# A change to a kernel

A Trainium2 kernel in raw Bass. Each change is traced through the code before it is run; then its result is given, and at the end why.

## The inputs

From the reference program:

~~~python
kernel_name = 'mk_seq_postln_d1_jaxref_r8_a4a2a6'
~~~

The reference program's inputs, by name, type and shape:

~~~text
L0_attn_x: float32 [8, 256, 128]
L0_attn_q_w: float32 [16, 64, 128]
L0_attn_q_b: float32 [16, 1, 64]
L0_attn_k_w: float32 [16, 64, 128]
L0_attn_k_b: float32 [16, 1, 64]
L0_attn_v_w: float32 [16, 64, 128]
L0_attn_v_b: float32 [16, 1, 64]
L0_attn_l_w: float32 [128, 1024]
L0_attn_l_b: float32 [1, 128]
L0_ffn_Wqkv: float32 [6, 128, 3072]
L0_ffn_q_scale: float32 [6, 64]
L0_ffn_k_scale: float32 [6, 64]
L0_ffn_Wo: float32 [6, 1024, 128]
L0_ffn_ln_g: float32 [6, 128]
L0_ffn_ln_b: float32 [6, 128]
L0_ffn_W1: float32 [6, 128, 682]
L0_ffn_b1: float32 [6, 682]
L0_ffn_W2: float32 [6, 341, 128]
L0_ffn_b2: float32 [6, 128]
~~~

## The kernel

This version passes the check below. Parts that the changes do not touch are left out, as marked.

~~~python
from contextlib import ExitStack
import numpy as np
import concourse.bass as bass
from concourse import mybir
F32 = mybir.dt.float32
BF16 = mybir.dt.bfloat16
I32 = mybir.dt.int32
ALU = mybir.AluOpType
ACT = mybir.ActivationFunctionType
AX = mybir.AxisListType
PARTS = 128
BATCHES, TOKENS, DIM = 8, 256, 128
HEADS, HEAD = 16, 64
INNER = HEADS * HEAD
PAIRS = HEADS // 2
LAYERS = 6
WINDOW = 32
TILES = TOKENS // PARTS
GROUPS = 4
PER_GROUP = HEADS // GROUPS
FF = int(DIM * 4 * 2 / 3)
FF_CHUNKS = [(0, 128), (128, 128), (256, FF - 256)]
UNITS = LAYERS * BATCHES
RING = 2 * BATCHES
EPS = 1e-5
RSQRT_BITS = 0x5F3759DF
QK_SCALE = 8.0
MASKED = -1e30
# ... lines 29 to 52 left out
    def __init__(self, n, par, count):
        self.n, self.par, self.count = n, par, count
        self.static = isinstance(n, int)
        self.live = not self.static or 0 <= n < count
    def back(self):
        return Unit(self.n - 1, 1 - self.par, self.count)
def lag(unit, s, k):
    return (unit, s - k) if s >= k else (unit.back(), s - k + 8)
def need(eng, sem, value):
    if not isinstance(value, int) or value > 0:
        eng.wait_ge(sem, value)
def over_units(eng, iteration, count, first, last):
    def at(i, par):
        iteration(Unit(i + 1, 1 - par, count), Unit(i, par, count), Unit(i - 1, 1 - par, count))
    for i in range(-1, first):
        at(i, i % 2)
    with eng.Fori(first, last, 2) as r:
        at(r, first % 2)
        at(r + 1, 1 - first % 2)
    for i in range(last, count + 2):
        at(i, i % 2)
def postln_kernel(nc, x, q_w, q_b, k_w, k_b, v_w, v_b, l_w, l_b, Wqkv, q_scale, k_scale, Wo,
# ... lines 75 to 77 left out
    with ctx:
        def sb(name, shape, dt=F32):
            return ctx.enter_context(nc.sbuf_tensor(name, shape, dt))
        def sem(name):
            return ctx.enter_context(nc.semaphore(name))
        psA = [ctx.enter_context(nc.psum_tensor(f"psA{i}", [PARTS, 512], F32)) for i in range(2)]
        psS = [ctx.enter_context(nc.psum_tensor(f"psS{i}", [PARTS, 512], F32)) for i in range(2)]
        psT = [ctx.enter_context(nc.psum_tensor(f"psT{i}", [PARTS, 512], F32)) for i in range(2)]
        psX = ctx.enter_context(nc.psum_tensor("psX", [PARTS, 512], F32))
        psC = ctx.enter_context(nc.psum_tensor("psC", [PARTS, 512], F32))
# ... lines 88 to 99 left out
        QB, KB, LB = 0, PAIRS, 2 * PAIRS
        LNG = LB + 1
# ... lines 102 to 107 left out
        X = sb("X", [PARTS, RING * TOKENS])
        x1 = sb("x1", [PARTS, BATCHES * TOKENS])
        arena = sb("arena", [PARTS, 8192])
        taken = [0]
        def part(columns, view=None, **sizes):
            ap = arena[:, taken[0]:taken[0] + columns]
            taken[0] += columns
            return ap.rearrange(view, **sizes) if view else ap
        wT = part(4 * INNER, "p (m n) -> p m n", m=4)
        xraw = part(BATCHES * TOKENS, "p (t d) -> p t d", d=DIM)
        raw_l = part(INNER, "p (c n) -> p c n", n=PARTS)
        vb = part(INNER)
# ... lines 120 to 123 left out
        PT = [part(512) for _ in range(2)]
        gate, hid = (part(3 * TOKENS, "p (c t) -> p c t", c=3) for _ in range(2))
        Sc = part(HEADS * WINDOW, "p (h k) -> p h k", k=WINDOW)[0:WINDOW]
        xn, xg = part(TOKENS), part(TOKENS)
        xs1 = [sb(f"xs1_{i}", [PARTS, TOKENS]) for i in range(2)]
        xs = [sb(f"xs{i}", [PARTS, TOKENS]) for i in range(2)]
        qT = [sb(f"qT{i}", [PARTS, PAIRS, TOKENS]) for i in range(2)]
        kT = [sb(f"kT{i}", [PARTS, PAIRS, TOKENS]) for i in range(2)]
        V = sb("V", [PARTS, 2, TILES, HEADS, HEAD])
        Vc_all = sb("Vc", [PARTS, 2 * HEADS * HEAD])
        Vc = Vc_all[0:WINDOW, :].rearrange("p (a h e) -> p a h e", a=2, e=HEAD)
        scales = Vc_all[:, 0:LAYERS * 4 * HEAD].rearrange("p (l j d) -> p l j d", l=LAYERS, j=4)
        cT = [sb(f"cT{i}", [PARTS, PAIRS, TOKENS]) for i in range(2)]
        n2 = [sb(f"n2{i}", [PARTS, 16]) for i in range(2)]
        rn = [sb(f"rn{i}", [PARTS, 16]) for i in range(2)]
        E = [sb(f"E{i}", [PARTS, 512]) for i in range(4)]
        mx = [sb(f"mx{i}", [PARTS, PER_GROUP]) for i in range(2)]
        nm = [sb(f"nm{i}", [PARTS, PER_GROUP]) for i in range(4)]
        sums = [sb(f"sums{i}", [PARTS, PER_GROUP]) for i in range(4)]
        corner_sums = sb("corner_sums", [WINDOW, PER_GROUP])
        rinv = [sb(f"rinv{i}", [PARTS, 4]) for i in range(4)]
        Vs = [sb(f"Vs{i}", [PARTS, 2, HEAD]) for i in range(4)]
        mc = sb("mc", [WINDOW, HEADS])
        Ec = [sb(f"Ec{i}", [WINDOW, 128]) for i in range(2)]
        PcT = [sb(f"PcT{i}", [WINDOW, 128]) for i in range(2)]
        xr = [sb(f"xr{i}", [PARTS, TOKENS]) for i in range(2)]
        xsh = [sb(f"xsh{i}", [PARTS, TOKENS]) for i in range(2)]
        csq = sb("csq", [PARTS, TOKENS])
        rstd = sb("rstd", [PARTS, TOKENS])
        var = sb("var", [PARTS, 16])
        rdev = sb("rdev", [PARTS, 16])
        guess = [sb(f"guess{i}", [PARTS, 16]) for i in range(2)]
        def quarters(t):
            return [t[:, 2 * k:2 * k + 2, :].rearrange("p c t -> p (c t)") for k in range(4)]
        y, y_squares, y_dev, yn, yo = (quarters(t) for t in (qT[0], kT[1], cT[0], qT[1], kT[0]))
        centred_y, spread_y = psS + psT, psA + [psX, psC]
        x_in = sem("x_in")
        raw_in = [sem(f"raw_in{i}") for i in range(4)]
        ident_in = sem("ident_in")
        const_in = sem("const_in")
        bias_in = sem("bias_in")
        param_in = sem("param_in")
        scale_in = sem("scale_in")
        wqkv_in = sem("wqkv_in")
# ... lines 168 to 172 left out
        sp_passed = sem("sp_passed")
        pool_passed = sem("pool_passed")
        act_passed = sem("act_passed")
        halves_ready = sem("halves_ready")
# ... lines 177 to 207 left out
        guarded = sem("guarded")
# ... lines 209 to 232 left out
        wo_done = sem("wo_done")
        resid = sem("resid")
        xsh_ready = sem("xsh_ready")
# ... lines 236 to 238 left out
        eps_added = sem("eps_added")
        rdev_done = sem("rdev_done")
        spread = sem("spread")
# ... lines 242 to 256 left out
        y_rdev = sem("y_rdev")
# ... lines 258 to 262 left out
        def bank1(s, j):
            return (psS, psT)[s % 2][j]
        def use_s(s):
            return s + 2 * (s > 3)
        CORNER_USE = 4
        def chunk_of(g, k):
            return 4 * (g // 2) + g % 2 + 2 * k
        def head_of(g, j):
            return 2 * PER_GROUP * (g // 2) + 2 * j + g % 2
        def table(layer, tile, which):
            return bass.ds(((layer * TILES + tile) * 4 + which) * HEAD, HEAD)
        def layer_of(n):
            if isinstance(n, int):
                return n // BATCHES
            return nc.s_assert_within(n >> 3, 0, LAYERS - 1, skip_runtime_bounds_check_because="a unit's number is under UNITS")
        def slot(u, first=0, count=TOKENS):
            return bass.ds((u & (RING - 1)) * TOKENS + first, count)
        def heads8(ap):
            return ap.rearrange("p (h d) -> p h d", d=HEAD)
        block = ctx.enter_context(nc.Block())
        @block.sync
        def _(sp):
# ... lines 285 to 291 left out
            for at, src in ((QB, q_b.rearrange("(c a) o p -> c (a o p)", a=2)), (KB, k_b.rearrange("(c a) o p -> c (a o p)", a=2)),
                            (LB, l_b), (LNG, ln_g), (LNB, ln_b), (B2, b2)):
                sp.dma_start(rows[at:at + src.shape[0], :], src).then_inc(param_in, 16)
            for c, (off, m) in enumerate(FF_CHUNKS):
                for k in range(2):
                    at = B1 + (3 * k + c) * LAYERS
                    sp.dma_start(rows[at:at + LAYERS, 0:m], b1[:, k * FF + off:k * FF + off + m]).then_inc(param_in, 16)
            sp.dma_start(vb[:, :], v_b.rearrange("h o p -> (o h p)").partition_broadcast(PARTS)).then_inc(bias_in, 16)
            for dst, src in ((mean, mean_d), (centre, centre_d), (band, band_d), (corner, corner_d), (rotary, rotary_d)):
# ... lines 301 to 308 left out
            def load_wqkv(layer):
                sp.dma_start(wqkv[:, bass.ds((layer & 1) * (3 * INNER), 3 * INNER)], Wqkv[bass.ds(layer, 1)].rearrange("o d n -> d (o n)")).then_inc(wqkv_in, 16)
            def load_wo(layer):
                heads = Wo[bass.ds(layer, 1)].rearrange("o (g a r p) d -> a p (o g) r d", g=GROUPS, a=2, r=2)
                for k in range(2):
                    for r in range(2):
                        sp.dma_start(wo[64 * k:64 * k + 64, r:PAIRS:2, :], heads[k][:, :, r, :]).then_inc(wo_in, 16)
            def load_w1(layer):
                sp.dma_start(w1[:, :], W1[bass.ds(layer, 1)].rearrange("o d n -> d (o n)")).then_inc(w1_in, 16)
            def load_w2(layer):
                sp.dma_start(w2[:, 0:2, :], W2[bass.ds(layer, 1), 0:256, :].rearrange("o (c p) d -> p (o c) d", p=PARTS)).then_inc(w2_in, 16)
                sp.dma_start(w2[0:FF - 256, 2, :], W2[bass.ds(layer, 1), 256:FF, :].rearrange("o p d -> p (o d)")).then_inc(w2_in, 16)
# ... lines 321 to 324 left out
            def corner_values(u):
                sp.wait_ge(v_stored, 4 * u + 2)
                sp.sem_inc(sp_passed, 1)
                need(sp, pv_done, 8 * u - 3)
                sp.sem_inc(sp_passed, 1)
                sp.dma_start(Vc[:, bass.ds(u & 1, 1)], V[PARTS - WINDOW:PARTS, bass.ds(u & 1, 1), 0]).then_inc(vc_in, 16)
# ... lines 331 to 336 left out
            def next_layer(layer, units, two_ahead):
                sp.wait_ge(wo_done, layer * BATCHES)
                sp.sem_inc(sp_passed, 1)
                load_wo(layer)
# ... lines 341 to 363 left out
        def _(pool):
            nc.gpsimd.memset(rows[:, :], 0.0).then_inc(cleared, 1)
            pool.wait_ge(const_in, 16 * 5)
            pool.wait_ge(scale_in, 16 * 6)
            rot = rotary[:, :].rearrange("p (t n) -> p t n", t=TILES)
            tab = tables[:, :].rearrange("p (l t n) -> p l t n", l=LAYERS, t=TILES)
            for layer in range(LAYERS):
                for tile in range(TILES):
                    nc.gpsimd.tensor_tensor(tab[:, layer, tile, :], rot[:, tile, :],
                                            scales[:, layer].rearrange("p a d -> p (a d)"), ALU.mult).then_inc(tables_ready, 1)
            def rsqrt(dst, src, t):
                pool.sem_inc(pool_passed, 1)
                nc.gpsimd.tensor_scalar(dst.bitcast(I32), src.bitcast(I32), -0.5, float(RSQRT_BITS), ALU.mult, ALU.add)
                for _ in range(3):
                    pool.drain()
                    nc.gpsimd.tensor_tensor(t, dst, dst, ALU.mult)
                    pool.drain()
                    nc.gpsimd.tensor_tensor(t, t, src, ALU.mult)
                    pool.drain()
                    nc.gpsimd.tensor_scalar(t, t, -0.5, 1.5, ALU.mult, ALU.add)
                    pool.drain()
                    last = nc.gpsimd.tensor_tensor(dst, dst, t, ALU.mult)
                return last
            def first_attention(a, b, c):
                if c.live:
                    pool.wait_ge(eps1, c.n + 1)
                    rsqrt(rdev[:, 0:2], var[:, 0:2], guess[0][:, 0:2]).then_inc(rdev1, 1)
            over_units(pool, first_attention, BATCHES, 2, BATCHES - 2)
            def iteration(a, b, c):
                for s in range(8):
                    if c.live and s == 5:
                        pool.wait_ge(eps_added, c.n + 1)
                        need(pool, spread, c.n)
                        rsqrt(rdev[:, 0:2], var[:, 0:2], guess[0][:, 0:2]).then_inc(rdev_done, 1)
                    if a.live:
                        pool.wait_ge(sin_done, 8 * a.n + s + 1)
                        nc.gpsimd.tensor_tensor(qs[s % 4][:, :], qs[s % 4][:, :], qc[s % 2][:, :], ALU.add).then_inc(added, 1)
                    if a.live and s % 2:
                        k = (s // 2) % 2
                        pool.wait_ge(guarded, 4 * a.n + s // 2 + 1)
                        rsqrt(rn[k][:, :], n2[k][:, :], guess[1][:, :])
                        pool.drain()
                        for j in range(2):
                            t = qs[(s - 1 + j) % 4]
                            nc.gpsimd.tensor_tensor(heads8(t[:, :]), heads8(t[:, :]), rn[k][:, 8 * j:8 * j + 8].unsqueeze(2).to_broadcast([PARTS, 8, HEAD]),
                                                    ALU.mult).then_inc(rotated, 1)
            pool.wait_ge(tables_ready, LAYERS * TILES)
            over_units(pool, iteration, UNITS, FIRST, LAST)
            pool.wait_ge(y_eps, 1)
            rsqrt(rdev[:, :], var[:, :], guess[0][:, :]).then_inc(y_rdev, 1)
        @block.tensor
        def _(pe):
            pe.wait_ge(ident_in, 16)
            for n in range(12):
                if n < 4:
                    pe.wait_ge(x_in, 16)
                elif n % 2 == 0:
                    pe.wait_ge(raw_in[(n - 4) // 2], 16)
                need(pe, turned_out, n - 1)
                for j in range(4):
                    src = xraw[:, 4 * n + j, :] if n < 4 else raw[(n - 4) // 2][:, 4 * (n % 2) + j, :]
                    mm = nc.tensor.transpose(psT[n % 2][:, 128 * j:128 * j + 128], src, ident[:, :])
                mm.then_inc(turned, 1)
            pe.wait_ge(param_in, 16 * 12)
            pe.wait_ge(turned_out, 11)
            nc.tensor.transpose(psT[0][:, 0:128], rows[:, :], ident[:, :]).then_inc(turned, 1)
            pe.wait_ge(turned_out, 13)
            def variances(bank, at, tiles, squares=csq):
                for t in range(tiles):
                    mm = nc.tensor.matmul(bank[:, at + t:at + t + 1], squares[:, 128 * t:128 * t + 128], mean[:, 0:1], start=True, stop=True)
                return mm
            def spread_out(bank, at, tiles, first=0):
                for t in range(tiles):
                    mm = nc.tensor.matmul(bank[:, at + 128 * t:at + 128 * t + 128], rdev[:, first + t:first + t + 1].to_broadcast([PARTS, PARTS]), ident[:, :], start=True, stop=True)
                return mm
            def first_attention(a, b, c):
                for s in range(8):
                    if b.live:
                        for j in range(2):
                            need(pe, exp1, 4 * (8 * b.n + s - 2) + 2 * j + 2)
                            if j == 0:
                                pe.wait_ge(qk1_stored, 8 * b.n + s + 1)
                            for t in range(2):
                                mm = nc.tensor.matmul(bank1(s, j)[:, 256 * t:256 * t + 256], kT[b.par][64 * j:64 * j + 64, s, 128 * t:128 * t + 128],
# ... lines 448 to 475 left out
                    if c.live and s == 2:
                        pe.wait_ge(resid1, c.n + 1)
                        nc.tensor.matmul(psC[:, 0:256], centre[:, :], xr[c.par][:, :], start=True, stop=True).then_inc(centred1, 1)
                    if c.live and s == 3:
                        pe.wait_ge(csq1, c.n + 1)
                        variances(psC, 256, 2).then_inc(var1, 1)
                    if c.live and s == 5:
                        pe.wait_ge(rdev1, c.n + 1)
                        spread_out(psC, 256, 2).then_inc(spread1, 1)
            pe.wait_ge(const_in, 16 * 5)
            over_units(pe, first_attention, BATCHES, 2, BATCHES - 2)
            def free_scores(b, k):
                u, k = (b.n, k - 2) if k >= 2 else (b.n - 1, k + 8)
                if CORNER_USE <= k < CORNER_USE + 2:
                    need(pe, corner_stored, 2 * u + k - CORNER_USE + 1)
                else:
                    need(pe, exped, 8 * u + (k if k < CORNER_USE else k - 2) + 1)
            def free_turn(kinds):
                for s_, unit, slot in kinds:
                    if unit.live:
                        need(pe, s_, 8 * unit.n + slot + 1)
            def iteration(a, b, c):
                for s in range(8):
# ... lines 499 to 503 left out
                    def turn_weights():
                        pe.wait_ge(weighted, 8 * bp2.n + sb2 + 1)
                        free_turn([(a_stored, ap1, sa1)] + ([(p_stored, bp4, sb4)] if b.static else []))
                        for j in range(PER_GROUP):
                            mm = nc.tensor.transpose(psT[s % 2][:, 128 * j:128 * j + 128], E[sb2 % 4][:, 128 * j:128 * j + 128], ident[:, :])
                        mm.then_inc(p_turned, 1)
# ... lines 510 to 521 left out
                    if b.live:
# ... lines 523 to 525 left out
                        if s < 4:
                            pe.wait_ge(a_stored, 8 * b.n + (2 if g < 2 else 4))
                        nc.tensor.matmul(psS[k][:, :], ident_h[:, :], band_h[:, :, :].rearrange("p h k -> p (h k)"), start=True, stop=False, skip_group_check=True)
                        for j in range(PER_GROUP):
# ... lines 530 to 545 left out
                    if c.live and s == 5:
                        pe.wait_ge(csq_done, c.n + 1)
                        variances(psC, 256, 2).then_inc(var_done, 1)
                    if a.live and s % 2:
                        w = s // 2
# ... lines 551 to 583 left out
            def feed_forward(a, c, c1, s):
                if c1.live and s == 0:
                    off, m = FF_CHUNKS[2]
                    need(pe, v_stored, 4 * a.n if not a.static else 4 * min(a.n, UNITS))
                    nc.tensor.matmul(psA[1][0:m, 0:256], w1[:, FF + off:FF + off + m], xg[:, :], start=True, stop=True)
                    nc.tensor.matmul(psA[1][0:m, 256:512], w1[:, off:off + m], xg[:, :], start=True, stop=True).then_inc(gates_done, 1)
                if c1.live and s == 1:
                    pe.wait_ge(gate_stored, 2 * c1.n + 1)
                    for k in range(2):
                        mm = nc.tensor.matmul(psC[:, 256 * k:256 * k + 256], w1[:, 128 * k:128 * k + 128], xg[:, :], start=True, stop=True)
                    mm.then_inc(a_done, 1)
                if c1.live and s == 2:
# ... lines 596 to 607 left out
                    pe.wait_ge(wo_in, (layer_of(c.n) + 1) * 64)
                    need(pe, hid_done, 2 * c.n)
                if s == 2 or s == 3:
                    for h in range(4 * (s - 2), 4 * (s - 2) + 4):
                        mm = nc.tensor.matmul(psC[:, 0:256], wo[:, h, :], cT[c.par][:, h, :], start=h == 0, stop=h == PAIRS - 1)
                if s == 3:
                    mm.then_inc(wo_done, 1)
                if s == 4:
                    pe.wait_ge(xsh_ready, c.n + 1)
                    nc.tensor.matmul(psC[:, 0:256], centre[:, :], xsh[c.par][:, :], start=True, stop=True).then_inc(centred, 1)
                if s == 6:
                    pe.wait_ge(rdev_done, c.n + 1)
                    spread_out(psC, 256, 2).then_inc(spread, 1)
                if s == 7:
                    pe.wait_ge(xg_done, c.n + 1)
                    pe.wait_ge(w1_in, (layer_of(c.n) + 1) * 16)
                    for k in range(2):
                        mm = nc.tensor.matmul(psC[:, 256 * k:256 * k + 256], w1[:, FF + 128 * k:FF + 128 * k + 128], xg[:, :], start=True, stop=True)
                    mm.then_inc(gates_done, 1)
            pe.wait_ge(x_written, BATCHES)
            pe.wait_ge(halves_ready, 7)
            over_units(pe, iteration, UNITS, FIRST, LAST)
            for k in range(4):
                pe.wait_ge(y_ready, k + 1)
                nc.tensor.matmul(centred_y[k][:, :], centre[:, :], y[k], start=True, stop=True).then_inc(y_centred, 1)
            for k in range(4):
                pe.wait_ge(y_sq, k + 1)
                variances(psC, 4 * k, 4, y_squares[k]).then_inc(y_var, 1)
            pe.wait_ge(y_rdev, 1)
            for k in range(4):
                spread_out(spread_y[k], 0, 4, 4 * k).then_inc(y_spread, 1)
            for k in range(4):
                pe.wait_ge(y_normed, k + 1)
# ... lines 641 to 644 left out
        def _(act):
            for n in range(12):
                act.wait_ge(turned, n + 1)
                dst = X[:, BATCHES * TOKENS + 512 * n:BATCHES * TOKENS + 512 * n + 512] if n < 4 else wT[:, (n - 4) // 2, 512 * (n % 2):512 * (n % 2) + 512]
                nc.scalar.copy(dst, psT[n % 2][:, :]).then_inc(turned_out, 1)
            act.wait_ge(turned, 13)
            nc.scalar.copy(cols[:, :], psT[0][:, 0:128]).then_inc(turned_out, 1)
            act.wait_ge(turned_out, 13)
            def first_attention(a, b, c):
                for s in range(8):
# ... lines 655 to 660 left out
                    if ub.live and ub is not b or (ub.live and s):
                        act.wait_ge(pv1, 2 * (8 * ub.n + sb_) + 2)
                        need(act, wl_done, ub.n - 1)
                        nc.scalar.copy(cT[ub.par][:, sb_, :], psX[:, 0:256]).then_inc(ctx1, 1)
                    if b.live:
                        for j in range(2):
# ... lines 667 to 672 left out
                    if c.live and s == 2:
                        act.wait_ge(centred1, c.n + 1)
                        need(act, var1, c.n)
                        nc.scalar.activation(csq[:, 0:256], psC[:, 0:256], ACT.Square).then_inc(csq1, 1)
                    if c.live and s == 6:
                        act.wait_ge(spread1, c.n + 1)
                        need(act, x_written, c.n)
                        nc.scalar.copy(rstd[:, 0:256], psC[:, 256:512]).then_inc(rstd1, 1)
            over_units(act, first_attention, BATCHES, 2, BATCHES - 2)
            def feed_forward(c, c1, s):
                if c1.live and s == 0:
                    act.wait_ge(gates_done, 2 * c1.n + 1)
                    act.sem_inc(act_passed, 1)
                    need(act, hid_done, 2 * c1.n)
                    act.sem_inc(act_passed, 1)
                    for k in range(2):
                        ins = nc.scalar.activation(gate[:, k, :], psC[:, 256 * k:256 * k + 256], ACT.Identity, bias=cols[:, bass.ds(layer_of(c1.n) + B1 + (3 + k) * LAYERS, 1)])
                    ins.then_inc(gate_stored, 1)
                if c1.live and s == 1:
                    m = FF_CHUNKS[2][1]
                    act.wait_ge(gates_done, 2 * c1.n + 2)
                    act.sem_inc(act_passed, 1)
                    need(act, w2_done, c1.n)
                    act.sem_inc(act_passed, 1)
                    nc.scalar.activation(gate[0:m, 2, :], psA[1][0:m, 0:256], ACT.Identity, bias=cols[0:m, bass.ds(layer_of(c1.n) + B1 + 5 * LAYERS, 1)])
                    nc.scalar.activation(hid[0:m, 2, :], psA[1][0:m, 256:512], ACT.Identity, bias=cols[0:m, bass.ds(layer_of(c1.n) + B1 + 2 * LAYERS, 1)]).then_inc(gate_stored, 1)
            def iteration(a, b, c):
                for s in range(8):
                    feed_forward(c, c.back(), s)
                    if b.live and s == 4:
                        need(act, corner_shifted, 4 * b.n)
                        for r in range(2):
                            act.wait_ge(corner_maxed, 2 * b.n + r + 1)
                            nc.scalar.copy(Sc[:, PAIRS * r:PAIRS * r + PAIRS, :].rearrange("p h k -> p (h k)"), psS[r][0:WINDOW, 0:256]).then_inc(corner_stored, 1)
                    bp2, sb2 = lag(b, s, 2)
                    if bp2.live:
                        act.wait_ge(p_turned, 8 * bp2.n + sb2 + 1)
                        need(act, pv_done, 8 * bp2.n + sb2 - 1)
                        nc.scalar.copy(PT[sb2 % 2][:, :], psT[s % 2][:, :]).then_inc(p_stored, 1)
                    if a.live:
                        act.wait_ge(proj_done, 12 * a.n + s + s // 2 + 1)
                        need(act, summed, 8 * a.n + s - 1)
                        nc.scalar.activation(sq[s % 2][:, :], psA[0][:, :], ACT.Square).then_inc(squared, 1)
                    if c.live and s == 4:
                        act.wait_ge(resid, c.n + 1)
                        nc.scalar.copy(xsh[c.par][0:64, :], xr[c.par][0:64, :])
                        nc.scalar.copy(xsh[c.par][64:128, 1:TOKENS], xr[c.par][64:128, 0:TOKENS - 1]).then_inc(xsh_ready, 1)
                    apa, sa = lag(a, s, 3)
                    def store_turned():
                        tile, half, which = sa // 4, (sa // 2) % 2, sa % 2
                        act.wait_ge(a_turned, 8 * apa.n + sa + 1)
                        need(act, scored, 10 * (apa.n - 1))
                        dst = (kT if which else qT)[apa.par]
                        nc.scalar.copy(dst[:, 4 * half:4 * half + 4, 128 * tile:128 * tile + 128],
                                       psT[(s + 1) % 2][:, :].rearrange("p (c t) -> p c t", c=4)).then_inc(a_stored, 1)
                    if apa.live and s % 2 == 0:
                        store_turned()
                    if b.live:
                        k = use_s(s) % 2
                        act.wait_ge(maxed, 12 * b.n + s + 1 + max(s - 3, 0))
                        for j in range(PER_GROUP):
                            ins = nc.scalar.activation(E[s % 4][:, 128 * j:128 * j + 128], psS[k][:, 128 * j:128 * j + 128], ACT.Exp, bias=mx[s % 2][:, j:j + 1],
# ... lines 735 to 739 left out
                    if a.live and s % 2:
                        w = s // 2
                        act.wait_ge(proj_done, 12 * a.n + 3 * w + 3)
                        need(act, pv_done, 8 * (a.n - 1))
                        nc.scalar.copy(V[:, a.par, w // 2, 8 * (w % 2):8 * (w % 2) + 8, 0:HEAD], heads8(psA[1][:, :])).then_inc(v_stored, 1)
                    if apa.live and s % 2:
                        store_turned()
                    if c.live and s == 4:
                        act.wait_ge(centred, c.n + 1)
                        need(act, var_done, c.n)
                        nc.scalar.activation(csq[:, 0:256], psC[:, 0:256], ACT.Square).then_inc(csq_done, 1)
                    if c.live and s == 6:
                        act.wait_ge(spread, c.n + 1)
                        need(act, xn_done, c.n)
                        nc.scalar.copy(rstd[:, 0:256], psC[:, 256:512]).then_inc(rstd_done, 1)
                    if bp2.live:
                        tile, g = sb2 // 4, sb2 % 4
# ... lines 757 to 766 left out
            act.wait_ge(x_written, BATCHES)
            nc.scalar.copy(x1[:, :], X[:, 0:BATCHES * TOKENS]).then_inc(x1_kept, 1)
            over_units(act, iteration, UNITS, FIRST, LAST)
            for k in range(4):
                act.wait_ge(y_centred, k + 1)
                nc.scalar.activation(y_squares[k], centred_y[k][:, :], ACT.Square).then_inc(y_sq, 1)
            for k in range(4):
                act.wait_ge(y_spread, k + 1)
                nc.scalar.copy(y_dev[k], spread_y[k][:, :]).then_inc(y_rstd, 1)
            for k in range(4):
                act.wait_ge(y_turned, k + 1)
                nc.scalar.copy(yo[k], centred_y[k][:, :]).then_inc(y_out, 1)
        @block.vector
        def _(dve):
# ... lines 781 to 787 left out
            def first_input(u, par):
                need(dve, proj1, 12 * (u - 1))
                nc.vector.tensor_copy(xs1[par][:, :], X[:, slot(u + BATCHES)]).then_inc(xs1_ready, 1)
            def first_attention(a, b, c):
                for s in range(8):
                    if c.live and s == 2:
                        dve.wait_ge(wl_done, c.n + 1)
                        nc.vector.scalar_tensor_tensor(out=xr[c.par][:, :], in0=psC[:, 0:256], scalar=lb[:, :], in1=X[:, slot(c.n + BATCHES)],
                                                       op0=ALU.add, op1=ALU.add).then_inc(resid1, 1)
                    if c.live and s == 4:
                        dve.wait_ge(var1, c.n + 1)
                        nc.vector.tensor_scalar(var[:, 0:2], psC[:, 256:258], EPS, None, ALU.add).then_inc(eps1, 1)
                    if c.live and s == 7:
                        dve.wait_ge(rstd1, c.n + 1)
                        nc.vector.tensor_tensor(X[:, slot(c.n)], psC[:, 0:256], rstd[:, 0:256], ALU.mult).then_inc(x_written, 1)
                    if b.live:
                        for j in range(2):
                            i = 2 * (8 * b.n + s) + j
                            dve.wait_ge(score1, i + 1)
                            nc.vector.tensor_reduce(mx[j][:, 0:2], bank1(s, j)[:, :].rearrange("p (t q) -> p t q", t=2), AX.X, ALU.max).then_inc(max1, 1)
                            dve.wait_ge(max1, i + 1)
                            need(dve, exp1, 4 * (8 * b.n + s - 2) + 2 * j + 2)
                            nc.vector.tensor_scalar(nm[2 * (s % 2) + j][:, 0:2], mx[j][:, 0:2], -(HEAD ** -0.5), None, ALU.mult).then_inc(nm1, 1)
                    if a.live and s % 2:
                        w = s // 2
                        dve.wait_ge(proj1, 12 * a.n + 3 * w + 3)
                        dve.wait_ge(bias_in, 16)
                        nc.vector.tensor_tensor(V[:, a.par, w // 2, 8 * (w % 2):8 * (w % 2) + 8, 0:HEAD], heads8(psA[1][:, :]),
                                                heads8(vb[:, 512 * (w % 2):512 * (w % 2) + 512]), ALU.add).then_inc(v1_stored, 1)
                    if b.live:
                        for j in range(2):
# ... lines 819 to 832 left out
            def unit_input(u, par):
                need(dve, proj_done, 12 * (u - 1))
                dve.wait_ge(x_written, u + 1)
                nc.vector.tensor_copy(xs[par][0:64, :], X[0:64, slot(u)])
                nc.vector.tensor_copy(xs[par][64:128, 1:TOKENS], X[64:128, slot(u, 0, TOKENS - 1)]).then_inc(xs_ready, 1)
            def feed_forward(c, c1, s):
                if c1.live and s == 3:
                    dve.wait_ge(w2_done, c1.n + 1)
                    nc.vector.scalar_tensor_tensor(out=X[:, slot(c1.n + BATCHES)], in0=psA[1][:, 0:256],
                                                   scalar=cols[:, bass.ds(layer_of(c1.n) + B2, 1)], in1=xr[c1.par][:, :], op0=ALU.add, op1=ALU.add).then_inc(x_written, 1)
                if not c.live:
                    return
                if s == 7:
                    normalise(c)
            def normalise(c):
                dve.wait_ge(rstd_done, c.n + 1)
                nc.vector.tensor_tensor(xn[:, :], psC[:, 0:256], rstd[:, 0:256], ALU.mult).then_inc(xn_done, 1)
                dve.wait_ge(xn_done, c.n + 1)
                need(dve, a_done, c.n)
                nc.vector.tensor_scalar(xg[:, :], xn[:, :], cols[:, bass.ds(layer_of(c.n) + LNG, 1)], cols[:, bass.ds(layer_of(c.n) + LNB, 1)], ALU.mult, ALU.add).then_inc(xg_done, 1)
            def iteration(a, b, c):
                for s in range(8):
                    feed_forward(c, c.back(), s)
                    if b.live and s == 4:
                        for r in range(2):
                            dve.wait_ge(scored, 10 * b.n + CORNER_USE + r + 1)
                            nc.vector.tensor_reduce(mc[:, PAIRS * r:PAIRS * r + PAIRS], psS[r][0:WINDOW, 0:256].rearrange("p (h k) -> p h k", k=WINDOW),
                                                    AX.X, ALU.max, negate=True).then_inc(corner_maxed, 1)
                    bp1, sb1 = lag(b, s, 1)
                    e, ec = E[sb1 % 4], Ec[sb1 % 2][:, :].rearrange("p (h k) -> p h k", k=WINDOW)
                    i1, ci = 8 * bp1.n + sb1, 4 * bp1.n + sb1 - 4
                    if bp1.live and sb1 >= 4:
                        dve.wait_ge(corner_exped, ci + 1)
                        nc.vector.tensor_reduce(corner_sums[:, :], ec, AX.X, ALU.add).then_inc(corner_summed, 1)
                    if b.live:
                        m, g = mx[s % 2], s % 4
                        dve.wait_ge(scored, 10 * b.n + use_s(s) + 1)
                        nc.vector.tensor_reduce(m[:, :], heads4(psS[use_s(s) % 2][:, :]), AX.X, ALU.max, negate=True).then_inc(maxed, 1)
                    if c.live and s == 4:
                        dve.wait_ge(wo_done, c.n + 1)
                        nc.vector.tensor_tensor(xr[c.par][:, :], psC[:, 0:256], X[:, slot(c.n)], ALU.add).then_inc(resid, 1)
                    if bp1.live:
                        dve.wait_ge(exped, i1 + 1)
                        if sb1 >= 4:
                            dve.wait_ge(corner_summed, ci + 1)
                            nc.vector.tensor_tensor(sums[sb1 % 4][0:WINDOW, :], sums[sb1 % 4][0:WINDOW, :], corner_sums[:, :], ALU.add).then_inc(sums_whole, 1)
                    if b.live and s >= 4:
                        dve.wait_ge(maxed, 12 * b.n + 2 * s - 3)
                        dve.wait_ge(corner_maxed, 2 * b.n + 2)
                        nc.vector.tensor_tensor(m[0:WINDOW, :], m[0:WINDOW, :], mc[:, kept(g)], ALU.min).then_inc(maxed, 1)
                    if bp1.live:
                        if sb1 >= 4:
                            dve.wait_ge(sums_whole, ci + 1)
                        nc.vector.reciprocal(rinv[sb1 % 2][:, :], sums[sb1 % 4][:, :]).then_inc(recip_done, 1)
                    if b.live and s >= 4:
# ... lines 888 to 890 left out
                        nc.vector.tensor_tensor(Ec[s % 2][:, :].rearrange("p (h k) -> p h k", k=WINDOW), Sc[:, kept(g), :],
                                                m[0:WINDOW, :].unsqueeze(2).to_broadcast([WINDOW, PER_GROUP, WINDOW]), ALU.add).then_inc(corner_shifted, 1)
                    if bp1.live:
                        dve.wait_ge(recip_done, i1 + 1)
# ... lines 895 to 904 left out
                    if c1.live and s == 2:
                        m = FF_CHUNKS[2][1]
                        dve.wait_ge(gelu_done, 2 * c1.n + 1)
                        nc.vector.tensor_tensor(hid[0:m, 2, :], hid[0:m, 2, :], gate[0:m, 2, :], ALU.mult).then_inc(hid2_done, 1)
                        for k in range(2):
                            dve.wait_ge(a_done, c1.n + 1)
                            dve.wait_ge(gelu_done, 2 * c1.n + 2)
                            nc.vector.scalar_tensor_tensor(out=hid[:, k, :], in0=psC[:, 256 * k:256 * k + 256], scalar=cols[:, bass.ds(layer_of(c1.n) + B1 + k * LAYERS, 1)],
                                                           in1=gate[:, k, :], op0=ALU.add, op1=ALU.mult).then_inc(hid_done, 1)
                    if c.live and s == 5:
                        dve.wait_ge(var_done, c.n + 1)
                        need(dve, rdev_done, c.n)
                        nc.vector.tensor_scalar(var[:, 0:2], psC[:, 256:258], EPS, None, ALU.add).then_inc(eps_added, 1)
                    if a.live:
                        tile, which = s // 4, s % 2
                        i = 8 * a.n + s
                        rotated_half = heads8(psA[0][:, :]).rearrange("p h (a d) -> p h a d", a=2)[:, :, ::-1, :]
                        dve.wait_ge(squared, i + 1)
                        need(dve, added, i - 1)
                        nc.vector.tensor_tensor(heads8(qc[s % 2][:, :]), heads8(psA[0][:, :]),
                                                tables[:, table(layer_of(a.n), tile, 2 * which)].unsqueeze(1).to_broadcast([PARTS, 8, HEAD]), ALU.mult).then_inc(cos_done, 1)
                        need(dve, a_turned, i - 3)
                        nc.vector.tensor_tensor(heads8(qs[s % 4][:, :]).rearrange("p h (a d) -> p h a d", a=2), rotated_half,
                                                tables[:, table(layer_of(a.n), tile, 2 * which + 1)].rearrange("p (o a d) -> p o a d", o=1, a=2)
                                                .to_broadcast([PARTS, 8, 2, HEAD // 2]), ALU.mult).then_inc(sin_done, 1)
                        norms = n2[(s // 2) % 2]
                        need(dve, rotated, i - 3 - s % 2)
                        nc.vector.tensor_reduce(norms[:, 8 * which:8 * which + 8], heads8(sq[s % 2][:, :]), AX.X, ALU.add).then_inc(summed, 1)
                        if which:
                            dve.wait_ge(summed, i + 1)
                            nc.vector.tensor_scalar(norms[:, :], norms[:, :], 1e-24, None, ALU.max).then_inc(guarded, 1)
                    if s == 6 and (not a.static or 0 < a.n + 1 < UNITS):
                        unit_input(a.n + 1, 1 - a.par)
            def kept(g):
                at = PAIRS * (g % 2) + PER_GROUP * (g // 2)
                return slice(at, at + PER_GROUP)
            def heads4(ap):
                return ap.rearrange("p (h k) -> p h k", k=PARTS)
            dve.wait_ge(x_written, BATCHES)
            dve.wait_ge(x1_kept, 1)
            dve.wait_ge(tables_ready, LAYERS * TILES)
            unit_input(0, 0)
            over_units(dve, iteration, UNITS, FIRST, LAST)
            dve.wait_ge(x_written, UNITS + BATCHES)
            for k in range(4):
                nc.vector.tensor_tensor(y[k], X[:, 512 * k:512 * k + 512], x1[:, 512 * k:512 * k + 512], ALU.add).then_inc(y_ready, 1)
            dve.wait_ge(y_var, 4)
            nc.vector.tensor_scalar(var[:, :], psC[:, 0:16], EPS, None, ALU.add).then_inc(y_eps, 1)
            for k in range(4):
                dve.wait_ge(y_rstd, k + 1)
                nc.vector.tensor_tensor(yn[k], centred_y[k][:, :], y_dev[k], ALU.mult).then_inc(y_normed, 1)
FIRST, LAST = 2, UNITS - 2
_INS = ["L0_attn_x", "L0_attn_q_w", "L0_attn_q_b", "L0_attn_k_w", "L0_attn_k_b", "L0_attn_v_w", "L0_attn_v_b", "L0_attn_l_w", "L0_attn_l_b",
        "L0_ffn_Wqkv", "L0_ffn_q_scale", "L0_ffn_k_scale", "L0_ffn_Wo", "L0_ffn_ln_g", "L0_ffn_ln_b", "L0_ffn_W1", "L0_ffn_b1", "L0_ffn_W2", "L0_ffn_b2"]
def kernel(**inputs):
# ... lines 960 to 964 left out
    for name, a in given + [(f"const_{n}_dram", a) for n, a in constants().items()]:
# ... lines 966 to 968 left out
        args.append(nc.dram_tensor(name, a.shape, mybir.dt.from_np(a.dtype), kind="ExternalInput").ap())
    args.append(nc.dram_tensor("out_0_dram", (BATCHES, TOKENS, DIM), F32, kind="ExternalOutput").ap())
# ... lines 971 to 974 left out
~~~

## The check

Each version is built for the chip and then run in the instruction-level simulator with its race detector on. The run must end, and the outputs must be finite and agree with the reference within bounds. A version can fail by a data race, a semaphore race, a deadlock, NaN or inf, wrong values, a read of memory that it has not written, or a refusal by the build. The simulator fills memory that was never written with NaN and refuses most reads of bytes that still belong to an earlier tile.

## Change 1, to the kernel above

~~~diff
--- before.py
+++ after.py
@@ -134,8 +134,8 @@
         Vc = Vc_all[0:WINDOW, :].rearrange("p (a h e) -> p a h e", a=2, e=HEAD)
         scales = Vc_all[:, 0:LAYERS * 4 * HEAD].rearrange("p (l j d) -> p l j d", l=LAYERS, j=4)
         cT = [sb(f"cT{i}", [PARTS, PAIRS, TOKENS]) for i in range(2)]
-        n2 = [sb(f"n2{i}", [PARTS, 16]) for i in range(2)]
-        rn = [sb(f"rn{i}", [PARTS, 16]) for i in range(2)]
+        n2 = [sb(f"n2{i}", [PARTS, HEADS + TILES]) for i in range(2)]
+        rn = [sb(f"rn{i}", [PARTS, HEADS + TILES]) for i in range(2)]
         E = [sb(f"E{i}", [PARTS, 512]) for i in range(4)]
         mx = [sb(f"mx{i}", [PARTS, PER_GROUP]) for i in range(2)]
         nm = [sb(f"nm{i}", [PARTS, PER_GROUP]) for i in range(4)]
@@ -152,7 +152,7 @@
         rstd = sb("rstd", [PARTS, TOKENS])
         var = sb("var", [PARTS, 16])
         rdev = sb("rdev", [PARTS, 16])
-        guess = [sb(f"guess{i}", [PARTS, 16]) for i in range(2)]
+        guess = [sb(f"guess{i}", [PARTS, HEADS + TILES]) for i in range(2)]
         def quarters(t):
             return [t[:, 2 * k:2 * k + 2, :].rearrange("p c t -> p (c t)") for k in range(4)]
         y, y_squares, y_dev, yn, yo = (quarters(t) for t in (qT[0], kT[1], cT[0], qT[1], kT[0]))
@@ -391,18 +391,27 @@
             over_units(pool, first_attention, BATCHES, 2, BATCHES - 2)
             def iteration(a, b, c):
                 for s in range(8):
-                    if c.live and s == 5:
+                    if a.live and s % 2:
+                        k, joint = (s // 2) % 2, c.live and s == 5
+                        if joint:
+                            pool.wait_ge(eps_added, c.n + 1)
+                            pool.sem_inc(pool_passed, 1)
+                            need(pool, spread, c.n)
+                            pool.sem_inc(pool_passed, 1)
+                        n = HEADS + TILES if joint else HEADS
+                        pool.wait_ge(guarded, 4 * a.n + s // 2 + 1)
+                        last = rsqrt(rn[k][:, 0:n], n2[k][:, 0:n], guess[1][:, 0:n])
+                        if joint:
+                            last.then_inc(rdev_done, 1)
+                    elif c.live and s == 5:
                         pool.wait_ge(eps_added, c.n + 1)
                         need(pool, spread, c.n)
                         rsqrt(rdev[:, 0:2], var[:, 0:2], guess[0][:, 0:2]).then_inc(rdev_done, 1)
                     if a.live:
                         pool.wait_ge(sin_done, 8 * a.n + s + 1)
                         nc.gpsimd.tensor_tensor(qs[s % 4][:, :], qs[s % 4][:, :], qc[s % 2][:, :], ALU.add).then_inc(added, 1)
+                        pool.drain()
                     if a.live and s % 2:
-                        k = (s // 2) % 2
-                        pool.wait_ge(guarded, 4 * a.n + s // 2 + 1)
-                        rsqrt(rn[k][:, :], n2[k][:, :], guess[1][:, :])
-                        pool.drain()
                         for j in range(2):
                             t = qs[(s - 1 + j) % 4]
                             nc.gpsimd.tensor_tensor(heads8(t[:, :]), heads8(t[:, :]), rn[k][:, 8 * j:8 * j + 8].unsqueeze(2).to_broadcast([PARTS, 8, HEAD]),
@@ -410,7 +419,7 @@
             pool.wait_ge(tables_ready, LAYERS * TILES)
             over_units(pool, iteration, UNITS, FIRST, LAST)
             pool.wait_ge(y_eps, 1)
-            rsqrt(rdev[:, :], var[:, :], guess[0][:, :]).then_inc(y_rdev, 1)
+            rsqrt(rdev[:, :], var[:, :], guess[0][:, 0:16]).then_inc(y_rdev, 1)
         @block.tensor
         def _(pe):
             pe.wait_ge(ident_in, 16)
@@ -432,7 +441,7 @@
                 for t in range(tiles):
                     mm = nc.tensor.matmul(bank[:, at + t:at + t + 1], squares[:, 128 * t:128 * t + 128], mean[:, 0:1], start=True, stop=True)
                 return mm
-            def spread_out(bank, at, tiles, first=0):
+            def spread_out(bank, at, tiles, first=0, rdev=rdev):
                 for t in range(tiles):
                     mm = nc.tensor.matmul(bank[:, at + 128 * t:at + 128 * t + 128], rdev[:, first + t:first + t + 1].to_broadcast([PARTS, PARTS]), ident[:, :], start=True, stop=True)
                 return mm
@@ -617,7 +626,7 @@
                     nc.tensor.matmul(psC[:, 0:256], centre[:, :], xsh[c.par][:, :], start=True, stop=True).then_inc(centred, 1)
                 if s == 6:
                     pe.wait_ge(rdev_done, c.n + 1)
-                    spread_out(psC, 256, 2).then_inc(spread, 1)
+                    spread_out(psC, 256, 2, 0, rn[0][:, HEADS:HEADS + TILES] if a.live else rdev).then_inc(spread, 1)
                 if s == 7:
                     pe.wait_ge(xg_done, c.n + 1)
                     pe.wait_ge(w1_in, (layer_of(c.n) + 1) * 16)
@@ -704,6 +713,10 @@
                         for r in range(2):
                             act.wait_ge(corner_maxed, 2 * b.n + r + 1)
                             nc.scalar.copy(Sc[:, PAIRS * r:PAIRS * r + PAIRS, :].rearrange("p h k -> p (h k)"), psS[r][0:WINDOW, 0:256]).then_inc(corner_stored, 1)
+                    if c.live and s == 4:
+                        act.wait_ge(resid, c.n + 1)
+                        nc.scalar.copy(xsh[c.par][0:64, :], xr[c.par][0:64, :])
+                        nc.scalar.copy(xsh[c.par][64:128, 1:TOKENS], xr[c.par][64:128, 0:TOKENS - 1]).then_inc(xsh_ready, 1)
                     bp2, sb2 = lag(b, s, 2)
                     if bp2.live:
                         act.wait_ge(p_turned, 8 * bp2.n + sb2 + 1)
@@ -713,10 +726,6 @@
                         act.wait_ge(proj_done, 12 * a.n + s + s // 2 + 1)
                         need(act, summed, 8 * a.n + s - 1)
                         nc.scalar.activation(sq[s % 2][:, :], psA[0][:, :], ACT.Square).then_inc(squared, 1)
-                    if c.live and s == 4:
-                        act.wait_ge(resid, c.n + 1)
-                        nc.scalar.copy(xsh[c.par][0:64, :], xr[c.par][0:64, :])
-                        nc.scalar.copy(xsh[c.par][64:128, 1:TOKENS], xr[c.par][64:128, 0:TOKENS - 1]).then_inc(xsh_ready, 1)
                     apa, sa = lag(a, s, 3)
                     def store_turned():
                         tile, half, which = sa // 4, (sa // 2) % 2, sa % 2
@@ -864,13 +873,13 @@
                     if bp1.live and sb1 >= 4:
                         dve.wait_ge(corner_exped, ci + 1)
                         nc.vector.tensor_reduce(corner_sums[:, :], ec, AX.X, ALU.add).then_inc(corner_summed, 1)
+                    if c.live and s == 4:
+                        dve.wait_ge(wo_done, c.n + 1)
+                        nc.vector.tensor_tensor(xr[c.par][:, :], psC[:, 0:256], X[:, slot(c.n)], ALU.add).then_inc(resid, 1)
                     if b.live:
                         m, g = mx[s % 2], s % 4
                         dve.wait_ge(scored, 10 * b.n + use_s(s) + 1)
                         nc.vector.tensor_reduce(m[:, :], heads4(psS[use_s(s) % 2][:, :]), AX.X, ALU.max, negate=True).then_inc(maxed, 1)
-                    if c.live and s == 4:
-                        dve.wait_ge(wo_done, c.n + 1)
-                        nc.vector.tensor_tensor(xr[c.par][:, :], psC[:, 0:256], X[:, slot(c.n)], ALU.add).then_inc(resid, 1)
                     if bp1.live:
                         dve.wait_ge(exped, i1 + 1)
                         if sb1 >= 4:
@@ -914,7 +923,7 @@
                     if c.live and s == 5:
                         dve.wait_ge(var_done, c.n + 1)
                         need(dve, rdev_done, c.n)
-                        nc.vector.tensor_scalar(var[:, 0:2], psC[:, 256:258], EPS, None, ALU.add).then_inc(eps_added, 1)
+                        nc.vector.tensor_scalar(n2[0][:, HEADS:HEADS + TILES] if a.live else var[:, 0:2], psC[:, 256:258], EPS, None, ALU.add).then_inc(eps_added, 1)
                     if a.live:
                         tile, which = s // 4, s % 2
                         i = 8 * a.n + s
@@ -932,7 +941,7 @@
                         nc.vector.tensor_reduce(norms[:, 8 * which:8 * which + 8], heads8(sq[s % 2][:, :]), AX.X, ALU.add).then_inc(summed, 1)
                         if which:
                             dve.wait_ge(summed, i + 1)
-                            nc.vector.tensor_scalar(norms[:, :], norms[:, :], 1e-24, None, ALU.max).then_inc(guarded, 1)
+                            nc.vector.tensor_scalar(norms[:, 0:HEADS], norms[:, 0:HEADS], 1e-24, None, ALU.max).then_inc(guarded, 1)
                     if s == 6 and (not a.static or 0 < a.n + 1 < UNITS):
                         unit_input(a.n + 1, 1 - a.par)
             def kept(g):
~~~

### Trace

1. The hunks, in diff order.
 - `n2`, `rn`: width 16 to `HEADS + TILES` = 18.
 - `guess`: width 16 to 18.
 - Pool `iteration`: `rsqrt` for odd `s` moves ahead of the add. At `s == 5` with `a` and `c` live it covers 18 columns of `n2[0]`/`rn[0]` and increments `rdev_done`. A drain follows every add; the drain after `rsqrt` goes.
 - Pool tail: `guess[0][:, 0:16]`.
 - `spread_out`: gains an `rdev` argument. PE at `s == 6` reads `rn[0][:, 16:18]` when `a.live`.
 - ACT: the `xsh` copies move ahead of `p_turned` and `proj_done`.
 - DVE: `resid` moves ahead of `maxed`; eps goes to `n2[0][:, 16:18]` when `a.live`; the guard is limited to 16 columns.

2. Shapes. Six tensors grow by 8 bytes a partition, 48 bytes in all before padding. The total cannot be formed, because lines 88 to 107 are partly left out. The tail `rsqrt` takes `rdev` and `var` (16 wide) with `guess[0][:, 0:16]`, so widths agree. The first-attention call uses `0:2` throughout. The joint call uses `0:18` three times and the others `0:16` three times. `rn[0][:, HEADS:HEADS + TILES]` is sliced again with `first + t` = 0, 1, inside its two columns. The default `rdev=rdev` binds the outer tensor, as nothing in the PE function assigns that name first.

3. Do the three engines choose the same buffer? At i = -1 and 0, `c.n` is -2 and -1, so no eps occurs. At i = 1, `a.n` = 2 and `c.n` = 0: joint, DVE writes `n2[0]`, PE reads `rn[0]`. In the loop both units are dynamic, hence live. At i = 46, `a.n` = 47 and `c.n` = 45: joint. At i = 47, `a.n` = 48 is dead and `c.n` = 46: DVE writes `var`, Pool takes the `elif`, PE reads `rdev`. At i = 48 the same holds for unit 47. At i = 49, `c` is dead. The choice agrees on every trip, and `rdev_done` gets one increment per `c`.

4. Is `k` right for the joint call? At `s == 5`, `(5 // 2) % 2` = 0, which matches the fixed `n2[0]` and `rn[0]`. DVE's `norms = n2[(s // 2) % 2]` at s = 4, 5 is also `n2[0]`, so columns 0:16 are that unit's norms. Pool waits `guarded` at `4 * a.n + 3`, the increment DVE gives at s = 5. It also waits `eps_added` at `c.n + 1`, so columns 16:18 are written before their first read.

5. Could columns 16:18 be overwritten early? DVE waits `need(dve, rdev_done, c.n)`, so the previous unit's joint `rsqrt` has read them. The `s == 1` call uses `n = HEADS` and touches neither `n2[0][:, 16:18]` nor `rn[0][:, 16:18]`. The guard is now `norms[:, 0:HEADS]`, so it leaves them alone. On the output side Pool waits `need(pool, spread, c.n)` before rewriting `rn[0][:, 16:18]`, so PE's earlier matmuls have finished. The two new `sem_inc(pool_passed, 1)` have no printed waiter; any in left-out lines cannot be judged.

6. Columns 0:16 of `n2[0]`: DVE's next write, at s = 0 of unit n + 1, waits `rotated` at `8(n+1) - 3` = 8n + 5. The multiplies of s = 1, 3, 5 give counts to 8n + 6, and the fifth one comes after the s = 5 `rsqrt`. Inside a unit, the s = 4 write waits 8n + 1, the first multiply after the s = 1 `rsqrt`. Both close.

7. Pool against itself. The Trainium skill warns that consecutive Pool instructions are no barrier between the Q7 cores. The removed drain stood between the last write of `rn` and the multiply. Now the order is `rsqrt`, add, `pool.drain()`, multiply: the one drain covers both `rn[k]` and the freshly added `qs[s % 4]`. The other operand, `qs[(s - 1) % 4]`, was added one step earlier and drained there. The add between them uses `qs` and `qc` only. The next `rsqrt` writes `guess[1]` two steps later, after drains. `rn[k]` was last read four steps earlier, also drained. Every read-after-write on Pool has a drain.

8. Does the added `guarded` wait before the add close a cycle? At odd s, Pool waits for DVE step s. DVE there needs `added` at i - 1, the count after Pool step s - 1; `a_turned` at i - 3; and `rotated` at i - 4. For s = 5 these are 8n + 4, 8n + 2 and 8n + 1. Pool has added s = 0 to 4 and rotated at s = 1 and 3, so none needs Pool's step 5. DVE's own eps for `c` precedes its `a` block and waits only `var_done` and earlier units' `rdev_done`.

9. `rdev_done` now depends on the norms of `a` at s = 5, and PE waits for it at s = 6. Does DVE's step 5 need PE's step 6? It needs `squared` i + 1, thus `proj_done` at `12 * a.n + 8`. The value projection `w = s // 2` stands in PE's step s, after the variances; the lines of the query/key projection are left out. ACT's step 5 waits its `proj_done` before ACT's step 6, where `spread` is awaited. The `a_turned` count 8n + 2 covers transposes 0 and 1 only, which ACT stores at steps 3 and 4 under `lag(a, s, 3)`. Every printed dependency stays at step 5 or earlier, so no cycle shows.

10. Moved `resid`. DVE at s = 4 waits `wo_done` at `c.n + 1`, incremented in PE's step 3, before waiting for the step-4 score. Nothing printed in PE's step 3 needs `maxed` of step 4, and `free_scores` for uses 4 and 5 asks `exped` of steps 2 and 3. DVE's preceding corner reduction already awaits those scores. `xr[c.par]` was last read by DVE for a unit two back, ahead of DVE increments that PE awaits before this `wo_done`, and by that unit's ACT copy, whose `xsh_ready` led through `centred` to the later chain. `psC` is kept until PE's `wait_ge(xsh_ready, c.n + 1)`.

11. Moved `xsh`. ACT first does the corner copies, whose `corner_maxed` precedes `resid` on DVE. Then it waits `resid`, which depends only on step 3 of PE. The copies no longer wait for `p_turned` or `proj_done`, but use neither `psT` nor `psA`. PE's earlier read of `xsh[c.par]` is two units back; ACT itself waited `centred` for it. So the move drops no ordering these buffers need.

12. The tail. At i = 47, DVE writes `var[:, 0:2]` after `rdev_done` 46, long after Pool's first-attention reads. PE's `spread1` reads of `rdev` precede `x_written`, behind which the whole main loop starts. Operands are legal: DVE reads PSUM and writes fp32 SBUF; Pool sees SBUF only; PE's stationary operand is SBUF with a zero step, as before.

13. Weighing: no fault survives. The riskiest new access is PE's read of `rn[0][:, 16:18]` against Pool's next joint write; it closes by `pe.wait_ge(rdev_done, c.n + 1)` and `need(pool, spread, c.n)`. The residual doubt is the unseen place of PE's projections relative to its step 6. The forecast is a pass.

Verdict before the run: it passes the check (chance of passing: 88 in 100).

### Result

The version passed the check.

## Why change 1 passed

A near version read memory that it had not written, or went out of bounds:

~~~text
RuntimeError: Attempt to read data for sbuf tensor n20 (id: 37) accessed memory that's partially uninitialized
~~~

From that version to this one:

~~~diff
--- before.py
+++ after.py
@@ -942,5 +942,5 @@
                         if which:
                             dve.wait_ge(summed, i + 1)
-                            nc.vector.tensor_scalar(norms[:, :], norms[:, :], 1e-24, None, ALU.max).then_inc(guarded, 1)
+                            nc.vector.tensor_scalar(norms[:, 0:HEADS], norms[:, 0:HEADS], 1e-24, None, ALU.max).then_inc(guarded, 1)
                     if s == 6 and (not a.static or 0 < a.n + 1 < UNITS):
                         unit_input(a.n + 1, 1 - a.par)
~~~

The place that could most easily have broken is the guard's operand. The change widens `n2` to 18 columns, but the norms reduction writes only `norms[:, 8 * which:8 * which + 8]`, columns 0 to 15. Columns 16:18 get data only from the eps write into `n2[0][:, HEADS:HEADS + TILES]`. That write first runs at i = 1, `s == 5`, when `c.n` is 0.

The guard runs much earlier: at i = -1, `s == 1`, unit 0 is `a` and `norms` is `n2[0]`. In `n2[1]` nothing printed ever writes those two columns. The line that keeps it right is the guard over `norms[:, 0:HEADS]`.

The near version kept `norms[:, :]` and so read all 18 columns. Its message names `n20`, which is `f"n2{i}"` with i = 0, and calls the read "partially uninitialized": 16 columns written, two not. The only differing line is that guard.

The deciding rule, from the check's statement and the message, is that every byte an elementwise instruction like the guard reads must have been written. Pool obeys it too: `n` is `HEADS` except in the joint call, which waits `eps_added` and `guarded` first.

On a chip. No chip run of this version is shown, and a pass in the simulator leaves that open.

The trace in hindsight. The forecast was right. Steps 4 and 5 decided it: step 4 has columns 16:18 "written before their first read", and step 5 quotes `norms[:, 0:HEADS]`, though for overwriting rather than for the first trip.

Step 8 is false in "the count after Pool step s - 1". At s = 5 the wait is for 8n + 4, reached after Pool step s - 2 = 3; the wait is weaker, so no cycle follows.

Step 2 overlooks the `elif` call among "the others": it takes `0:2` three times, so its widths agree too.

Step 11 claims too much in "depends only on step 3 of PE". With `b` live, DVE first waits `scored` up to 10 * b.n + 6 for the corner reductions, and the PE lines that issue those scores are left out.

Steps 8 to 11 leaned on left-out PE lines. The pass settles the doubt about PE's projections and about waiters on `pool_passed`, for the simulator only.

To carry over. When a tile is widened so that extra columns carry another value, find every instruction that still takes the whole tile, and check on its first trip that the new columns have been written, or that its slice leaves them out.
